# A change to a kernel

A Trainium2 kernel in raw Bass. Each change is traced through the code before it is run; then its result is given, and at the end why.

## The inputs

From the reference program:

~~~python
kernel_name = 'mk_gnn_ffn_d1_gnn_r8_dd4e93'
~~~

The reference program's inputs, by name, type and shape:

~~~text
x: float32 [6250, 256]
src: int32 [100000]
dst: int32 [100000]
edge_weight: float32 [100000]
L0_gnn_W1: float32 [256, 256]
L0_gnn_b1: float32 [256]
L0_gnn_W2: float32 [256, 256]
L0_gnn_b2: float32 [256]
L0_gnn_gamma: float32 [256]
L0_gnn_beta: float32 [256]
L0_ffn_gate_w: float32 [256, 8]
L0_ffn_gate_b: float32 [8]
L0_ffn_W1: float32 [8, 256, 512]
L0_ffn_b1: float32 [8, 512]
L0_ffn_W2: float32 [8, 512, 256]
L0_ffn_b2: float32 [8, 256]
~~~

## The kernel

This version passes the check below. Parts that the changes do not touch are left out, as marked.

~~~python
from contextlib import ExitStack, contextmanager
import concourse.bass as bass
from concourse import mybir
F32 = mybir.dt.float32
I32 = mybir.dt.int32
BF16 = mybir.dt.bfloat16
ALU = mybir.AluOpType
ACT = mybir.ActivationFunctionType
AX_X = mybir.AxisListType.X
P = 128
CH = 7
GT = 14
OH = 8
WIN = 448
DG = 16
BG = 4
RW = 256
HALO = 48
MAXIN = 40
DQ = 7
KEY = 8192
ASLOTS = 7
# ... lines 23 to 36 left out
        base, before = self.n, self.steps
# ... lines 38 to 42 left out
def gnn_ffn(nc, x, src, dst, edge_weight, g_W1, g_b1, g_W2, g_b2, g_gamma, g_beta,
# ... lines 44 to 46 left out
    NX, _, H = e_W1.shape
    KC = D // P
# ... lines 49 to 51 left out
    NP = NT * P
    NCH = NT // CH
    ET = -(-E // (P * 2 * GT)) * 2 * GT
    NG = ET // GT
    RB = -(-(ET + 2 * GT) // P)
    EC = RB * P
# ... lines 58 to 61 left out
    FT = (2 * N + NX * (P - 1)) // P
    assert NT == NCH * CH and NP == NW * WIN and EFULL == RB - 1 and ET % (2 * OH) == 0 and KC == 2
    NB = DG // BG
    DT = DG * GT
    DR = DT * P // RW
    BW = BG * P
    CELLS = NB * NP * BW
    UNITS = NB * NT
    PACE = GT * P * N // E
# ... lines 71 to 76 stand in the diff
    y_tab = [nc.dram_tensor(f"conv{n}_rows", (NP, D), F32, kind="Internal").ap() for n in range(2)]
    rows_x = nc.dram_tensor("rows_for_experts", (NP + P, D + 4), F32, kind="Internal").ap()
    with ExitStack() as ctx:
# ... lines 80 to 84 left out
        ACC = sb("ACC", KC * NP)
        arena = sb("arena", NX * (KC * H + HC * D))
        acc = ACC[:, :].rearrange("p (c n) -> p c n", c=KC)
# ... lines 88 to 92 left out
        G = arena[:, 0:at]
        S = arena[:, at:at + 2 * GT * P]
        eqw = arena[:, at:at + 8 * RW]
        wsum = arena[:, at + 8 * RW:at + 9 * RW]
        cell, hop = [arena[:, at + (9 + n) * RW:at + (9 + n) * RW + DT] for n in range(2)]
# ... lines 98 to 100 left out
        early_at = [A_in] + [G[:, h * GT * D:(h + 1) * GT * D] for h in range(2)]
# ... lines 102 to 106 left out
        cell_at, spare_at = [arena[:, rows_at + n * DT:rows_at + (n + 1) * DT] for n in range(2)]
# ... lines 108 to 131 left out
        eq8 = early(8 * (HALO + RW), BF16)
        had8 = early(8 * RW, BF16)
        had, had_f = early(RW, BF16), early(RW)
# ... lines 135 to 144 left out
        T8 = NT * NX
# ... lines 146 to 165 left out
        dstT, wT, dst_rel = [edge_cols[:, n * EC:(n + 1) * EC] for n in (1, 2, 3)]
        ring = edge_cols[:, 0:2 * CH * D]
# ... lines 168 to 174 left out
        ident, before, ones, not_pad = [sb(n, P) for n in ("ident", "before", "ones", "not_pad")]
# ... lines 176 to 182 left out
        gw = sb("gw", KC * NX)
# ... lines 184 to 190 left out
        mean_b, scale_b = sb("mean_b", D), sb("scale_b", D)
# ... lines 192 to 194 left out
        cell_i, cell_w = mean_b[:, 0:DT].bitcast(I32), scale_b[:, 0:DT]
# ... lines 196 to 203 left out
        def bank(b, cols, n=1):
            return psum[:, b:b + n, :].rearrange("p b f -> p (b f)")[:, 0:cols]
        ld_edges, ld_const, ld_exp = sem("ld_edges"), sem("ld_const"), sem("ld_exp")
        ld_x = [sem(f"ld_x{n}") for n in range(NCH)]
# ... lines 208 to 219 left out
        ld_rows, cells_at = sem("ld_rows"), sem("cells_at")
        pairs_summed, pairs_turned, cells_set = sem("pairs_summed"), sem("pairs_turned"), sem("cells_set")
        filled = [sem(f"filled{n}") for n in range(NB)]
        paired = [sem(f"paired{n}") for n in range(NB)]
        a_in = [sem(f"a_in{n}") for n in range(ASLOTS)]
        early_in = [sem(f"early_in{n}") for n in range(3)]
        dense_used, dense_added = sem("dense_used"), sem("dense_added")
# ... lines 227 to 237 left out
        ln_ready, lb_ready, lb_used = [sem(n) for n in ("ln_ready", "lb_ready", "lb_used")]
        ln2_set = sem("ln2_set")
        n_ready, n_turned, n_copied, logit_done = [sem(n) for n in ("n_ready", "n_turned", "n_copied", "logit_done")]
# ... lines 241 to 250 left out
        added_out = [sem(f"added_out{n}") for n in range(4)]
        xs_in = [sem(f"xs_in{n}") for n in range(XSLOTS // 2)]
        w1_in = [sem(f"w1_in{n}") for n in range(4)]
# ... lines 254 to 268 stand in the diff
        def finished(g):
            return NT if g == NG else max(0, min(NT, (PACE * g - SLACK) // P))
        def blocks_under(t):
            g = next(g for g in range(NG + 1) if finished(g) > t)
            under = [d for d in range(min(g, DG)) if PACE * d + SLACK + P > P * t]
            return under[-1] // BG + 1 if under else 0
        def finish_of(layer):
            plan = units_of(layer)
            ends = [next((k for k, (n, m) in enumerate(plan) if n + m >= (b + 1) * NT), GG - 1) for b in range(NB)]
            ends = [-1 if (b + 1) * NT <= BEFORE[layer] else e for b, e in enumerate(ends)]
            free = []
            for t in range(NT):
                g = next(g for g in range(NG + 1) if finished(g) > t)
                blocks = NB if layer == 0 else blocks_under(t)
                free.append(max(g - DG + 1, ends[blocks - 1] + 1 if blocks else 0, 0))
# ... lines 284 to 290 stand in the diff
                while n < NT and len(mine) < most and free[order[n]] <= k:
                    mine.append(n)
# ... lines 293 to 295 left out
        FINISH = [finish_of(layer) for layer in range(2)]
        SLOT_CH = [(NCH + 1) // 2, NCH // 2]
        FFN_TURNS = (FT - 2) // XSLOTS
        Y_DVE = 4
        def sliding(row, at, n, step, width):
            a = row[:, at:at + 1]
            return bass.AP(a.tensor, a.offset, [a.ap[0], [step, n], [1, width]])
# ... lines 303 to 312 left out
        def turned(j):
            return bank((0, 1, 3, 4, 5, 6, 7)[j], D)
        def hot_parts(c):
            rows = slice(c * CH, (c + 1) * CH)
# ... lines 317 to 323 left out
        with nc.Block() as block:
            @block.sync
            def _(sp):
# ... lines 327 to 337 left out
                for a, r in ((src, src_h), (dst, dst_h)):
                    rows = a[0:(DR + 1) * RW].rearrange("(p e) -> p e", e=RW)
                    sp.dma_start(r[0:DR, HALO:HALO + RW], rows[0:DR, :]).then_inc(ld_rows, 16)
                    sp.dma_start(r[0:DR, HALO + RW:RH], rows[1:DR + 1, 0:HALO]).then_inc(ld_rows, 16)
                    sp.dma_start(r[1:DR, 0:HALO], rows[0:DR - 1, RW - HALO:RW]).then_inc(ld_rows, 16)
                rows = edge_weight[0:DR * RW].rearrange("(p e) -> p e", e=RW)
                sp.dma_start(w_h[0:DR, HALO:HALO + RW], rows).then_inc(ld_rows, 16)
                sp.dma_start(w_h[0:DR - 1, HALO + RW:RH], rows[1:DR, 0:HALO]).then_inc(ld_rows, 16)
# ... lines 346 to 356 left out
                for b in range(NB):
                    sp.dma_start(pairs[b * NP * BW:(b + 1) * NP * BW, :].rearrange("(p r c) o -> p r (c o)", p=P, c=D),
                                 zeros[:, :].unsqueeze(1).broadcast_to([P, NP * BW // (P * D), D])).then_inc(filled[b], 16)
# ... lines 360 to 363 left out
                def load_early():
                    for q in range(BEFORE[0] // ASLOTS):
                        n = q * ASLOTS
                        if n % NT == 0:
                            sp.wait_ge(paired[n // NT], 16 * BG * GT)
                        if q >= 3:
                            sp.wait_ge(dense_used, (q - 2) * ASLOTS)
                        sp.dma_start(early_at[(q + 2) % 3].rearrange("p (u c) -> p u c", c=BW),
                                     pairs[n * P * BW:(n + ASLOTS) * P * BW, :].rearrange("(u p c) o -> p u (c o)", p=P, c=BW)
                                     ).then_inc(early_in[(q + 2) % 3], 16)
                def load_pairs(layer):
                    for n in range(BEFORE[layer], UNITS):
                        m = layer * UNITS + n
                        u = m % ASLOTS
                        if layer == 0 and n % NT == 0:
                            sp.wait_ge(paired[n // NT], 16 * BG * GT)
                        sp.wait_ge(dense_used, m - ASLOTS + 1)
                        sp.dma_start(A_in[:, u * BW:(u + 1) * BW],
                                     pairs[n * P * BW:(n + 1) * P * BW, :].rearrange("(p c) o -> p (c o)", c=BW)
                                     ).then_inc(a_in[u], 16)
                for c in range(NCH):
# ... lines 385 to 393 left out
                with sp.If(general == 0):
                    load_pairs(1)
                    sp.wait_ge(dense_used, 2 * UNITS)
# ... lines 397 to 400 left out
                sp.dma_start(X[TAIL:P, (NT - 1) * D:NT * D], zeros[TAIL:P, :]).then_inc(ld_x[NCH - 1], 16)
# ... lines 402 to 418 left out
                def first_weights(n):
# ... lines 420 to 422 left out
                    sp.dma_start(w1s[:, n % 4 * KC * H:(n % 4 + 1) * KC * H].rearrange("p (c h) -> p c h", c=KC),
                                 e_W1[bass.ds(e, 1), :, :].rearrange("e (c p) h -> p (e c) h", p=P)).then_inc(w1_in[n % 4], 16)
# ... lines 425 to 432 left out
            def _(pool):
# ... lines 434 to 453 left out
                g.iota(spare_at, [[P, DT]], base=0, channel_multiplier=1,
                       allow_small_or_imprecise_dtypes=True).then_inc(cells_at, 1)
# ... lines 456 to 460 left out
                pool.sem_inc(gen_turn, 1)
                pool.wait_ge(pads_set, 5)
# ... lines 463 to 475 stand in the diff
                    for n in range(2):
                        pool.wait_ge(y_stored[n], 16 * SLOT_CH[n] * (layer + 1))
                    with pool.If(general == 0):
                        for k in range(GG):
                            if k >= 2:
                                pool.wait_ge(summed, GG * layer + k - 1)
                            elif layer == 0:
                                pool.wait_ge(dense_used, BEFORE[0] - (2 - k) * ASLOTS)
                            for j in range(GT):
                                n, t = k % 2 * GT + j, (DG + k) * GT + j
                                pool.indirect_dma_start(
                                    G[:, n * D:(n + 1) * D], None, y_tab[layer],
                                    bass.IndirectOffsetOnAxis(srcT[:, t:t + 1], 0)).then_inc(gathered[n // 2], 16)
                    with pool.Else():
                        with pool.Fori(0, ET) as i:
                            pool.wait_ge(gen_staged, i + (ET * layer + 1))
                            take_turn(gen_turn, i + (ET * layer + 1))
                            pool.indirect_dma_start(
                                G[:, 0:D], None, y_tab[layer],
# ... lines 495 to 500 stand in the diff
                        g.tensor_tensor(a, a, bet[:, :], ALU.add).then_inc(lb_ready, 1)
                pool.wait_ge(logit_done, 1)
# ... lines 503 to 507 left out
                for c in range(NCH):
# ... lines 509 to 513 left out
                for c in range(1, 2 * NCH, 2):
                    rows, at, node = hot_parts(c)
                    pool.wait_ge(hot_at, c + 1)
                    g.tensor_tensor(node[:, :, 1], at.rearrange("p n t -> p t n"),
                                    tile_b[:, rows].unsqueeze(2).broadcast_to([P, CH, FT]), ALU.mult).then_inc(hot_tile, 1)
# ... lines 519 to 521 left out
                pool.wait_ge(total_set, 16 * (NCH + 1))
                def gather(n):
# ... lines 524 to 527 left out
                    pool.indirect_dma_start(xs[:, u * DX:(u + 1) * DX], None, rows_x,
                                            bass.IndirectOffsetOnAxis(slot_i[:, n:n + 1], 0)).then_inc(xs_in[u // 2], 16)
# ... lines 530 to 549 left out
            def _(act):
# ... lines 551 to 590 left out
                for i, t in enumerate(FINISH[1][0]):
# ... lines 592 to 596 left out
                    a.activation(ln[:, (i % 2) * D:(i % 2 + 1) * D].rearrange("p (c n) -> p c n", c=KC),
                                 acc[:, :, t * P:(t + 1) * P], ACT.Square).then_inc(sq_ready, 1)
                def norm_x(c):
                    act.wait_ge(ld_x[c], 80 if c == NCH - 1 else 32)
# ... lines 601 to 606 left out
                def copy_turned(c):
                    for j in range(CH):
                        q = c * CH + j
                        act.wait_ge(n_turned, q + 1)
                        a.activation(acc[:, :, q * P:(q + 1) * P], turned(j).rearrange("p (c n) -> p c n", c=KC),
                                     ACT.Copy).then_inc(n_copied, 1)
# ... lines 613 to 615 left out
                a.activation(sd_b, scale_b[:, :], ACT.Sqrt).then_inc(sd_set, 1)
                norm_x(1)
                for c in range(NCH):
                    tiles = slice(c * CH, (c + 1) * CH)
                    act.wait_ge(var_set, c + 4)
                    a.activation(rstd[:, tiles], rstd[:, tiles], ACT.Sqrt).then_inc(sd_set, 1)
                    if c:
                        copy_turned(c - 1)
                    act.wait_ge(ln2_set, c + 1)
                    for q in range(c * CH, (c + 1) * CH):
                        a.activation(acc[:, :, q * P:(q + 1) * P],
                                     X[:, q * D:(q + 1) * D].rearrange("p (c n) -> p c n", c=KC), ACT.Identity,
# ... lines 628 to 634 stand in the diff
                    if c >= 2:
                        act.wait_ge(xn_stored[c % 2], 16 * (c // 2))
                    for j in range(CH):
# ... lines 638 to 676 left out
            def _(dve):
# ... lines 678 to 680 left out
                v.memset(src_row[:, last0:EC], 0).then_inc(pads_set, 1)
                v.memset(dst_row[:, last0:EC], N - 1).then_inc(pads_set, 1)
                v.memset(w_row[:, last0:EC], 0.0).then_inc(pads_set, 1)
                v.memset(X[:, (NT - 1) * D:NT * D], 0.0).then_inc(pads_set, 1)
                v.memset(zeros[:, :], 0.0).then_inc(pads_set, 1)
                v.memset(src_h[:, 0:HALO], -1).then_inc(pads_set, 1)
                v.memset(dst_h[:, 0:HALO], -1).then_inc(pads_set, 1)
                v.memset(w_h[:, HALO + RW:RH], 0.0).then_inc(pads_set, 1)
# ... lines 689 to 695 left out
                v.tensor_copy(dstT[:, :], bank(0, EC, 2)).then_inc(dstT_set, 1)
# ... lines 697 to 721 left out
                chain(v.tensor_tensor(eqw[0:DR, 0:RW], first[:, HALO:HALO + RW],
                                      first[:, HALO + MAXIN + 1:HALO + MAXIN + 1 + RW], ALU.is_equal))
                chain(v.tensor_reduce(bad2[0:DR, 1:2], eqw[0:DR, 0:RW], AX_X, ALU.max))
                chain(v.tensor_scalar(bad2[0:DR, 2:3], bad2[0:DR, 0:1], float(2 ** 24 - KEY), bad2[0:DR, 1:2],
# ... lines 726 to 728 left out
                chain(v.tensor_scalar(bad[:, 0:1], bank(6, 1), 0.5, None, ALU.is_gt))
                v.tensor_copy(flag_i[:, 0:1], bad[:, 0:1]).then_inc(flag_set, 1)
                dve.wait_ge(edges_turned, 2)
# ... lines 732 to 771 stand in the diff
                tiles2 = tile_f[:, :].rearrange("p (g s) -> p g s", s=2)
                v.tensor_copy(tiles2[:, :, 0], tile_i[:, :])
# ... lines 774 to 776 left out
                v.tensor_tensor(second[:, 0:ET].rearrange("p (g t) -> p g t", t=GT),
                                dint[:, 0:ET].bitcast(F32).rearrange("p (g t) -> p g t", t=GT),
                                tiles2[:, :, 0:1].broadcast_to([P, NG, GT]), ALU.subtract)
                chain(v.tensor_copy(w_part[0], wT[:, :]))
                chain(v.tensor_tensor(w_rest, wT[:, :], w_part[0], ALU.subtract))
# ... lines 782 to 793 left out
                with dve.If(general == 0):
                    with dve.Fori(0, NG // (2 * DQ)) as i:
                        for h in range(2):
                            dve.wait_ge(oh_free, i * 2 + (h + 1))
                            v.tensor_copy(sums[:, bass.ds(i * (12 * DQ) + h * 6 * DQ, 6 * DQ)], bank(2 + h, 6 * DQ))
                            for q in range(h * DQ, (h + 1) * DQ):
                                v.tensor_copy(w_group[:, q * 6 * GT:(q + 1) * 6 * GT],
                                              w_split[:, bass.ds(i * (12 * DQ * GT) + q * 6 * GT, 6 * GT)])
                                v.tensor_tensor(lob[:, q * GT * P:(q + 1) * GT * P].rearrange("p (n t) -> p n t", t=GT),
                                                iota_b.rearrange("p (n t) -> p n t", t=GT),
                                                lo_b[:, bass.ds(i * (2 * DQ * GT) + q * GT, GT)].unsqueeze(1).broadcast_to(
                                                    [P, P, GT]), ALU.is_equal).then_inc(lob_ready, 1)
# ... lines 806 to 814 left out
                    v.tensor_scalar(tile_is[0:2 * NG, :], iota[0:2 * NG, 0:NT], tile_col[0:2 * NG, 0:1], None,
                                    ALU.is_equal).then_inc(deg_spread, 1)
                with dve.Else():
                    gen_chain(v.tensor_copy(dst_lo[:, :], dst_lo[:, :].bitcast(I32)))
                    gen_chain(v.tensor_copy(dst_hi[:, :], dint[:, :].bitcast(F32)))
                    with dve.Fori(0, ET // (2 * OH)) as i:
                        for h in range(2):
                            dve.wait_ge(oh_free, i * 2 + (h + 1))
                            for j in range(OH):
# ... lines 824 to 827 left out
                                v.tensor_scalar(HI[:, n * NT:(n + 1) * NT], iota[:, 0:NT], dst_hi[:, bass.ds(t, 1)],
                                                wT[:, bass.ds(t, 1)], ALU.is_equal, ALU.mult).then_inc(hi_ready, 1)
# ... lines 830 to 888 left out
                def set_shift(chain):
                    t = FINISH[1][0][0]
                    rows = acc[:, :, t * P:(t + 1) * P]
# ... lines 892 to 907 left out
                def aggregate(layer):
# ... lines 909 to 917 left out
                    with dve.If(general == 0):
# ... lines 919 to 936 left out
                        def add_group(k):
                            at = base_of(DG + k)
                            dve.wait_ge(summed, GG * layer + k + 1)
                            dve.wait_ge(added, GG * layer + k)
# ... lines 941 to 961 left out
                        dve.wait_ge(added, GG * (layer + 1))
                        v.memset(dscr[:, :], 0.0).then_inc(agg_done, 1)
                        finish_rest(layer, NT - len(FINISH[layer][2]), chain_fast)
                    with dve.Else():
                        with gen_chain.loop(ET, 1) as i:
                            v.tensor_copy(gstg[:, 0:1], srcT[:, bass.ds(i, 1)]).then_inc(gen_staged, 1)
                            gen_chain(v.tensor_scalar(dcol[:, :], offs[:, :], dstT[:, bass.ds(i, 1)], None, ALU.add))
                            for w in range(NW):
                                v.tensor_scalar(S[:, 0:WIN], iota[:, :], dcol[:, w:w + 1], wT[:, bass.ds(i, 1)],
                                                ALU.is_equal, ALU.mult).then_inc(gen_s, 1)
# ... lines 972 to 983 left out
                chain(v.scalar_tensor_tensor(out=scale_b[:, :], in0=bank(7, D), scalar=1.0 / N, in1=scale_b[:, :],
                                             op0=ALU.mult, op1=ALU.subtract))
                chain(v.tensor_scalar(scale_b[:, :], scale_b[:, :], 0.0, BN_EPS, ALU.max, ALU.add))
                v.tensor_copy(dscr[:, :], zeros[:, 0:1]).then_inc(var_set, 1)
                dve.wait_ge(sd_set, 3)
                chain(v.reciprocal(scale_b[:, :], sd_b))
                chain(v.tensor_tensor(scale_b[:, :], scale_b[:, :], gam[:, :], ALU.mult))
                chain(v.tensor_tensor(mean_b[:, :], mean_b[:, :], scale_b[:, :], ALU.mult))
                v.tensor_tensor(bet[:, :], bet[:, :], mean_b[:, :], ALU.subtract).then_inc(bn_set, 1)
                for c in range(NCH):
# ... lines 994 to 1004 stand in the diff
                    xc = X[:, c * CH * D:(c + 1) * CH * D]
                    chain(v.scalar_tensor_tensor(out=xc, in0=ring[:, n0:n0 + CH * D], scalar=0.0, in1=xc,
# ... lines 1007 to 1019 left out
                    v.scalar_tensor_tensor(out=nmr[:, tiles], in0=mean[:, tiles], scalar=-1.0, in1=rstd[:, tiles],
                                           op0=ALU.mult, op1=ALU.mult).then_inc(ln2_set, 1)
                def by_tile(ap):
                    return ap[:, :].rearrange("p (t e) -> p t e", e=NX)
                def per_tile(ap):
                    return ap[:, :].unsqueeze(2).broadcast_to([P, NT, NX])
                def per_expert(ap):
# ... lines 1027 to 1032 stand in the diff
                v.tensor_tensor(by_tile(prob), by_tile(prob), per_tile(red), ALU.subtract).then_inc(lmax_set, 1)
                dve.wait_ge(exp_done, 1)
                chain(v.tensor_reduce(red[:, :], by_tile(prob), AX_X, ALU.add))
                chain(v.reciprocal(cw1[:, :], red[:, :]))
                tt(by_tile(prob), by_tile(prob), per_tile(cw1), ALU.mult)
                for sel, cw in ((sel1, cw1), (sel2, cw2)):
                    chain(v.tensor_reduce(cw[:, :], by_tile(prob), AX_X, ALU.max))
                    tt(by_tile(sA), by_tile(prob), per_tile(cw), ALU.is_equal)
                    tt(by_tile(sA), by_tile(sA), per_expert(rank8), ALU.mult)
# ... lines 1042 to 1054 left out
                v.tensor_tensor(by_tile(prob), by_tile(sA), per_tile(valid), ALU.mult).then_inc(member_set, 1)
# ... lines 1056 to 1088 left out
                for c in range(2 * NCH):
                    if c >= 2:
                        dve.wait_ge(hot_used, c - 1)
                    rows, at, node = hot_parts(c)
# ... lines 1093 to 1120 left out
                def take_in(j, u):
# ... lines 1122 to 1127 left out
                    for k in range(2):
                        w = u * DX + D + 2 * k
                        v.tensor_scalar(wab[:, u % 2 * 2 + k:u % 2 * 2 + k + 1], xs[:, w + 1:w + 2], texp_f[:, bass.ds(j, 1)],
                                        xs[:, w:w + 1], ALU.is_equal, ALU.mult).then_inc(row_weights, 1)
# ... lines 1132 to 1135 left out
                def ffn_step(j, u):
# ... lines 1137 to 1143 left out
                    v.tensor_tensor(yb[:, (u % 2) * D:(u % 2 + 1) * D], bank(4 + u % 2, D),
                                    b2e[:, bass.ds(e * D, D)], ALU.add).then_inc(yb_ready, 1)
# ... lines 1146 to 1149 left out
            def _(pe):
# ... lines 1151 to 1153 left out
                def turn_edges(n, rows):
                    for b in range(RB):
                        ins = m.transpose(bank(2 * n, EC, 2)[:, b * P:(b + 1) * P], rows[:, b * P:(b + 1) * P], ident[:, :])
# ... lines 1157 to 1162 left out
                pe.wait_ge(edge_f, 2)
                turn_edges(2, src_rowf)
                pe.wait_ge(bad_set, 1)
# ... lines 1166 to 1177 stand in the diff
                    with pe.Fori(0, NG // (2 * DQ)) as i:
                        for h in range(2):
                            for r in range(DQ):
# ... lines 1181 to 1190 left out
                    m.transpose(bank(1, P)[0:2 * NG, :], tile_f[:, :], ident[:, :]).then_inc(deg_turned, 1)
# ... lines 1192 to 1226 left out
                def mean_of_first():
                    t = FINISH[1][0][0]
                    pe.wait_ge(lin_used, NT + 1)
                    m.matmul(bank(4 + (NT + 1) % 2, D).rearrange("p (c n) -> p c n", c=KC), ones[:, :],
                             acc[:, :, t * P:(t + 1) * P], start=True, stop=True).then_inc(first_mean, 1)
# ... lines 1232 to 1239 left out
                def aggregate(layer):
# ... lines 1241 to 1252 left out
                    with pe.If(general == 0):
                        def unit(n, table):
                            b, t = divmod(n, NT)
                            if t == 0 and b + NB * layer:
                                pe.wait_ge(dense_added, BG * (NB * layer + b))
                            for c in range(KC):
                                ins = m.matmul(bank(6 + c, BW), X[:, t * D + c * P:t * D + (c + 1) * P], table,
                                               start=(t == 0), stop=(t == NT - 1))
                            return ins
                        def dense(n):
                            mm = layer * UNITS + n - BEFORE[0]
                            u = mm % ASLOTS
                            pe.wait_ge(a_in[u], mm // ASLOTS * 16 + 16)
                            unit(n, A_in[:, u * BW:(u + 1) * BW]).then_inc(dense_used, 1)
                        if layer == 0:
                            for n in range(3):
                                turn_set(n)
                            sets, batches = 3, BEFORE[0] // ASLOTS
                            for q in range(batches):
                                pe.wait_ge(early_in[(q + 2) % 3], q // 3 * 16 + 16)
                                for u in range(ASLOTS):
                                    ins = unit(q * ASLOTS + u, early_at[(q + 2) % 3][:, u * BW:(u + 1) * BW])
                                    if q == batches - 1:
                                        ins.then_inc(dense_used, 1)
                                    elif u == ASLOTS - 1:
                                        ins.then_inc(dense_used, ASLOTS)
                                    if u % 3 == 2 and sets < SETS:
# ... lines 1280 to 1282 left out
                        for k, (first_unit, units) in enumerate(units_of(layer)):
                            if GG * layer + k >= 2:
                                pe.wait_ge(added, GG * layer + k - 1)
                            for j in range(GT):
                                n = k % 2 * GT + j
                                pe.wait_ge(s_ready, GG * GT * layer + k * GT + j + 1)
                                if j % 2 == 0:
                                    pe.wait_ge(gathered[n // 2], 32 * (GG // 2 * layer + k // 2 + 1))
# ... lines 1291 to 1294 left out
                                    ins.then_inc(summed, 1)
                                for d in range(units * j // GT, units * (j + 1) // GT):
# ... lines 1297 to 1304 stand in the diff
                                    linear(layer, i)
                        pe.wait_ge(added, GG * (layer + 1))
                        pe.wait_ge(dense_added, DG * (layer + 1))
                        linear_rest(layer, NT - len(FINISH[layer][2]))
# ... lines 1309 to 1330 left out
                def by_half(ap):
                    return ap.rearrange("p (c n) -> p c n", c=KC)
                pe.wait_ge(z_added, NT)
                add_up(acc_sum, ones, by_half(z_sum), first=True)
                add_up(acc_sum, not_pad, acc[:, :, (NT - 1) * P:NT * P], last=True).then_inc(sum_done, 1)
                pe.wait_ge(sq_used, NT)
# ... lines 1337 to 1356 stand in the diff
                m.matmul(bank(4, T8), ones[:, :], prob[:, :], start=True, stop=True).then_inc(rank_done, 1)
                for c in range(2 * NCH):
# ... lines 1359 to 1367 left out
                m.matmul(bank(3, 8), ident[:, :], zeros[:, 0:8], start=True, stop=True).then_inc(slots_done, 1)
                pe.wait_ge(b1_turned, 2)
                pe.wait_ge(ld_exp, 16 * NX)
# ... lines 1371 to 1430 left out
~~~

## The check

Each version is built for the chip and then run in the instruction-level simulator with its race detector on. The run must end, and the outputs must be finite and agree with the reference within bounds. A version can fail by a data race, a semaphore race, a deadlock, NaN or inf, wrong values, a read of memory that it has not written, or a refusal by the build. The simulator fills memory that was never written with NaN and refuses most reads of bytes that still belong to an earlier tile. The race detector takes semaphore waits and drains, with what follows from them, as order. Queue order serves between TensorE's matmuls and transposes, except in the row-tile case below; on another engine it does not order a compute instruction's write after an earlier compute instruction's read, whatever the distance. It also counts as data races, when nothing orders them, two engines on one PSUM bank and 32-partition quadrant, reads included; two matmuls from different row tiles of one tiling mode into one bank and quadrant; and two Pool instructions in which different Q7 cores both read or both write the same 16 partitions, the cores being counted from each operand's start partition. A wait on an engine's compute instruction covers its earlier compute instructions. Most reads of SBUF or PSUM bytes last written under another tensor's name are refused, padding included.

## Change 1, to the kernel above

~~~diff
--- before.py
+++ after.py
@@ -71,6 +71,8 @@
     GG = NG - DG
     assert NG % (2 * DQ) == 0 and DQ * GT * P <= 2 * GT * D + 2 * GT * P + ASLOTS * BG * P
     RH = HALO + RW + HALO
+    HW = RW // 2
+    assert HW == P
     assert NB * BG == DG and DR * RW == DT * P and DR <= P and UNITS % ASLOTS == 0 and GG % 2 == 0
     assert CELLS + DT * P < 2 ** 24 and MAXIN % 8 == 0 and MAXIN < HALO
     pairs = nc.dram_tensor("pair_weights", (CELLS + DT * P, 1), F32, kind="Internal").ap()
@@ -254,15 +256,16 @@
         f_turned, f_copied, h_done, h_act, o_done, ys_ready = [sem(n) for n in ("f_turned", "f_copied", "h_done", "h_act", "o_done", "ys_ready")]
         LOADS = 9
         ROW_LOADS = 8
-        BEFORE = (77, 0)
+        BEFORE = (63, 0)
         assert BEFORE[0] % ASLOTS == 0 and NT % ASLOTS == 0 and (UNITS - BEFORE[0]) % ASLOTS == 0
         SETS = -(-NT // 4)
-        PER_GROUP = (5, 5)
+        PER_GROUP = ((5, 1), (16, 3))
         TURN_LAG = 3
         def units_of(layer):
             n, plan = BEFORE[layer], []
             for g in range(GG):
-                m = min(PER_GROUP[layer], UNITS - n) if g < GG - 1 else UNITS - n
+                up, per = PER_GROUP[layer]
+                m = min(BEFORE[layer] + (g + 1) * up // per, UNITS) - n if g < GG - 1 else UNITS - n
                 plan.append((n, m))
                 n += m
             return plan
@@ -284,7 +287,7 @@
             order = sorted(range(NT), key=lambda t: (0 if layer == 0 else min(free[t], GG), t))
             groups, n = [], 0
             for k in range(GG):
-                most = 1 if layer == 1 and n == 0 else 2 if k in ends else 3
+                most = 1 if layer == 1 and n == 0 else 2 if k in ends else 4 - layer
                 if layer == 1 and n == 1 and groups[-1]:
                     most = 0
                 mine = []
@@ -463,13 +466,14 @@
                 pool.wait_ge(flag_set, 1)
                 general = pool.value_load(flag_i[0:1, 0:1], min_val=0, max_val=1)
                 with pool.If(general == 0):
-                    pool.wait_ge(cells_set, 1)
-                    for t in range(DT):
-                        b = t // (BG * GT)
-                        if t % (BG * GT) == 0:
-                            pool.wait_ge(filled[b], 16)
-                        pool.indirect_dma_start(pairs, bass.IndirectOffsetOnAxis(cell_i[:, t:t + 1], 0),
-                                                cell_w[:, t:t + 1], None).then_inc(paired[b], 16)
+                    for b in range(NB):
+                        pool.wait_ge(filled[b], 16)
+                        for h in range(2):
+                            pool.wait_ge(cells_set, h + 1)
+                            for r in range(b * BG * GT // 2, (b + 1) * BG * GT // 2):
+                                t = h * DR + r
+                                pool.indirect_dma_start(pairs, bass.IndirectOffsetOnAxis(cell_i[:, t:t + 1], 0),
+                                                        cell_w[:, t:t + 1], None).then_inc(paired[b], 16)
                 pool.wait_ge(src_ready, 1)
                 pool.wait_ge(sc_set, 1)
                 for layer in range(2):
@@ -495,6 +499,10 @@
                                 bass.IndirectOffsetOnAxis(gstg[:, 0:1], 0)).then_inc(gen_gathered, 16)
                 pool.wait_ge(bn_set, 1)
                 for c in range(NCH):
+                    for t in range(c * CH, (c + 1) * CH if c else 0):
+                        rows = acc[:, :, t * P:(t + 1) * P]
+                        g.tensor_tensor(rows, rows, scale_b[:, :].rearrange("p (c n) -> p c n", c=KC),
+                                        ALU.mult).then_inc(lb_ready, 1)
                     for j in range(CH):
                         pool.wait_ge(ln_ready, c * CH + j + 1)
                         a = slot(c % 2 * CH + j)
@@ -628,7 +636,6 @@
                                      bias=nmr[:, q:q + 1], scale=rstd[:, q:q + 1]).then_inc(n_ready, 1)
                     if c + 2 < NCH:
                         norm_x(c + 2)
-                copy_turned(NCH - 1)
                 act.wait_ge(lmax_set, 1)
                 a.activation(prob[:, :], prob[:, :], ACT.Exp).then_inc(exp_done, 1)
                 def expert_rows(c):
@@ -732,40 +739,46 @@
                 chain(v.tensor_copy(wT[:, :], bank(2, EC, 2)))
                 dve.wait_ge(edges_turned, 3)
                 v.tensor_copy(srcT[:, :], bank(4, EC, 2)).then_inc(src_ready, 1)
-                SPAN = HALO + RW
-                same = eq8[0:DR, :].rearrange("p (d i) -> p d i", d=8)
-                wsame = eqw[0:DR, :].rearrange("p (d i) -> p d i", d=8)
+                SPAN = HALO + HW
+                same = eq8[0:DR, 0:8 * SPAN].rearrange("p (d i) -> p d i", d=8)
+                wsame = eqw[0:DR, 0:8 * HW].rearrange("p (d i) -> p d i", d=8)
                 key, wrow = key_h[0:DR, :], w_h[0:DR, :]
-                had3 = had8[0:DR, :].rearrange("p (d i) -> p d i", d=8)
-                for c in range(MAXIN // 8):
-                    d0 = 8 * c + 1
-                    chain(v.tensor_tensor(same, key[:, 0:SPAN].unsqueeze(1).broadcast_to([DR, 8, SPAN]),
-                                          sliding(key, d0, 8, 1, SPAN), ALU.is_equal))
-                    v.tensor_tensor(wsame, same[:, :, HALO:SPAN], sliding(wrow, HALO + d0, 8, 1, RW), ALU.mult)
-                    chain(v.tensor_tensor(had3[:, 0:4], sliding(eq8[0:DR, :], HALO - d0, 4, SPAN - 1, RW),
-                                          sliding(eq8[0:DR, :], HALO - d0 + 4 * (SPAN - 1), 4, SPAN - 1, RW), ALU.max))
-                    v.tensor_tensor(had3[:, 4:6], had3[:, 0:2], had3[:, 2:4], ALU.max)
-                    chain(v.tensor_tensor(wsame[:, 0:4], wsame[:, 0:4], wsame[:, 4:8], ALU.add))
-                    v.tensor_tensor(had3[:, 6], had3[:, 4], had3[:, 5], ALU.max)
-                    chain(v.tensor_tensor(wsame[:, 0:2], wsame[:, 0:2], wsame[:, 2:4], ALU.add))
-                    v.tensor_tensor(had[0:DR, :], had3[:, 6], had3[:, 6] if c == 0 else had[0:DR, :], ALU.max)
-                    chain(v.tensor_tensor(wsame[:, 0], wsame[:, 0], wsame[:, 1], ALU.add))
-                    chain(v.tensor_tensor(wsum[0:DR, :], wsame[:, 0], wrow[:, HALO:SPAN] if c == 0 else wsum[0:DR, :],
-                                          ALU.add))
-                v.tensor_copy(had_f[0:DR, :], had[0:DR, :]).then_inc(pairs_summed, 1)
-                dve.wait_ge(cells_at, 1)
-                chain(v.scalar_tensor_tensor(out=cell, in0=bank(4, EC, 2)[:, 0:DT], scalar=float(BW),
-                                             in1=dst_rel[:, 0:DT], op0=ALU.mult, op1=ALU.add))
-                chain(v.scalar_tensor_tensor(out=cell, in0=cell_at, scalar=float(P), in1=cell, op0=ALU.mult, op1=ALU.add))
-                chain(v.scalar_tensor_tensor(out=hop, in0=spare_at, scalar=float(CELLS), in1=cell,
-                                             op0=ALU.add, op1=ALU.subtract))
-                dve.wait_ge(pairs_turned, 1)
-                turned4 = bank(0, 2 * 2 * DR).rearrange("p (x h r) -> p x r h", x=2, h=2)
-                v.tensor_copy(cell_w.rearrange("p (r h) -> p r h", h=2), turned4[:, 1])
-                chain(v.tensor_tensor(hop.rearrange("p (r h) -> p r h", h=2), hop.rearrange("p (r h) -> p r h", h=2),
-                                      turned4[:, 0], ALU.mult))
-                chain(v.tensor_tensor(cell, cell, hop, ALU.add))
-                v.tensor_copy(cell_i, cell).then_inc(cells_set, 1)
+                had3 = had8[0:DR, 0:8 * HW].rearrange("p (d i) -> p d i", d=8)
+                def by_half(ap, h):
+                    return ap.rearrange("p (r h) -> p h r", h=2)[:, h]
+                for h in range(2):
+                    o = h * HW
+                    had_h, wsum_h = had[0:DR, o:o + HW], wsum[0:DR, o:o + HW]
+                    for c in range(MAXIN // 8):
+                        d0 = 8 * c + 1
+                        chain(v.tensor_tensor(same, key[:, o:o + SPAN].unsqueeze(1).broadcast_to([DR, 8, SPAN]),
+                                              sliding(key, o + d0, 8, 1, SPAN), ALU.is_equal))
+                        v.tensor_tensor(wsame, same[:, :, HALO:SPAN], sliding(wrow, o + HALO + d0, 8, 1, HW), ALU.mult)
+                        chain(v.tensor_tensor(had3[:, 0:4], sliding(eq8[0:DR, :], HALO - d0, 4, SPAN - 1, HW),
+                                              sliding(eq8[0:DR, :], HALO - d0 + 4 * (SPAN - 1), 4, SPAN - 1, HW), ALU.max))
+                        v.tensor_tensor(had3[:, 4:6], had3[:, 0:2], had3[:, 2:4], ALU.max)
+                        chain(v.tensor_tensor(wsame[:, 0:4], wsame[:, 0:4], wsame[:, 4:8], ALU.add))
+                        v.tensor_tensor(had3[:, 6], had3[:, 4], had3[:, 5], ALU.max)
+                        chain(v.tensor_tensor(wsame[:, 0:2], wsame[:, 0:2], wsame[:, 2:4], ALU.add))
+                        v.tensor_tensor(had_h, had3[:, 6], had3[:, 6] if c == 0 else had_h, ALU.max)
+                        chain(v.tensor_tensor(wsame[:, 0], wsame[:, 0], wsame[:, 1], ALU.add))
+                        chain(v.tensor_tensor(wsum_h, wsame[:, 0], wrow[:, HALO + o:HALO + o + HW] if c == 0 else wsum_h,
+                                              ALU.add))
+                    v.tensor_copy(had_f[0:DR, o:o + HW], had_h).then_inc(pairs_summed, 1)
+                    if h == 0:
+                        dve.wait_ge(cells_at, 1)
+                    cells = slice(h * DR, (h + 1) * DR)
+                    chain(v.scalar_tensor_tensor(out=cell[:, cells], in0=by_half(bank(4, EC, 2)[:, 0:DT], h), scalar=float(BW),
+                                                 in1=by_half(dst_rel[:, 0:DT], h), op0=ALU.mult, op1=ALU.add))
+                    chain(v.scalar_tensor_tensor(out=cell[:, cells], in0=by_half(cell_at, h), scalar=float(P),
+                                                 in1=cell[:, cells], op0=ALU.mult, op1=ALU.add))
+                    chain(v.scalar_tensor_tensor(out=hop[:, cells], in0=by_half(spare_at, h), scalar=float(CELLS),
+                                                 in1=cell[:, cells], op0=ALU.add, op1=ALU.subtract))
+                    dve.wait_ge(pairs_turned, h + 1)
+                    v.tensor_copy(cell_w[:, cells], bank(h, 2 * DR)[:, DR:2 * DR])
+                    chain(v.tensor_tensor(hop[:, cells], hop[:, cells], bank(h, 2 * DR)[:, 0:DR], ALU.mult))
+                    chain(v.tensor_tensor(cell[:, cells], cell[:, cells], hop[:, cells], ALU.add))
+                    v.tensor_copy(cell_i[:, cells], cell[:, cells]).then_inc(cells_set, 1)
                 v.tensor_scalar(dst_lo[:, :].bitcast(I32), dint[:, :], P - 1, None, ALU.bitwise_and)
                 v.tensor_scalar(dst_hi[:, :].bitcast(I32), dint[:, :], P.bit_length() - 1, None, ALU.logical_shift_right)
                 chain(v.tensor_scalar(tile_i[:, :], base_i[:, :], P.bit_length() - 1, None, ALU.logical_shift_right))
@@ -994,11 +1007,12 @@
                     n0 = c % 2 * CH * D
                     l3 = tile3(ring[:, n0:n0 + CH * D])
                     conv = [acc[:, k, c * CH * P:(c + 1) * CH * P].rearrange("p (t n) -> p t n", n=P) for k in range(KC)]
-                    for k in range(KC):
-                        ins = v.tensor_tensor(conv[k], conv[k], scale_b[:, k * P:(k + 1) * P].unsqueeze(1).broadcast_to(
-                            [P, CH, P]), ALU.mult)
-                    chain(ins)
-                    dve.wait_ge(lb_ready, CH * (c + 1))
+                    if c == 0:
+                        for k in range(KC):
+                            ins = v.tensor_tensor(conv[k], conv[k], scale_b[:, k * P:(k + 1) * P].unsqueeze(1).broadcast_to(
+                                [P, CH, P]), ALU.mult)
+                        chain(ins)
+                    dve.wait_ge(lb_ready, CH * (2 * c + 1))
                     for k in range(KC):
                         ins = v.tensor_tensor(l3[:, :, k * P:(k + 1) * P], l3[:, :, k * P:(k + 1) * P], conv[k], ALU.add)
                     chain(ins)
@@ -1027,6 +1041,11 @@
                     return ap[:, :].unsqueeze(1).broadcast_to([P, NT, NX])
                 def tt(o, i0, i1, op):
                     chain(v.tensor_tensor(o, i0, i1, op))
+                for j in range(CH):
+                    q = (NCH - 1) * CH + j
+                    dve.wait_ge(n_turned, q + 1)
+                    v.tensor_copy(acc[:, :, q * P:(q + 1) * P], turned(j).rearrange("p (c n) -> p c n", c=KC)
+                                  ).then_inc(n_copied, 1)
                 dve.wait_ge(logit_done, 1)
                 tt(by_tile(prob), bank(2, T8).rearrange("p (t e) -> p t e", e=NX), per_expert(gb), ALU.add)
                 chain(v.tensor_reduce(red[:, :], by_tile(prob), AX_X, ALU.max))
@@ -1166,12 +1185,12 @@
                 m.matmul(bank(6, 1), ones[:, :], bad[:, 3:4], start=True, stop=True).then_inc(bad_sum, 1)
                 pe.wait_ge(flag_set, 1)
                 general = pe.value_load(flag_i[0:1, 0:1], min_val=0, max_val=1)
-                pe.wait_ge(pairs_summed, 1)
-                for x, rows in enumerate((had_f[0:DR, :], wsum[0:DR, :])):
-                    for h in range(2):
-                        ins = m.transpose(bank(0, 2 * 2 * DR)[:, (2 * x + h) * DR:(2 * x + h + 1) * DR],
-                                          rows[:, h * P:(h + 1) * P], ident[0:DR, 0:DR])
-                ins.then_inc(pairs_turned, 1)
+                for h in range(2):
+                    pe.wait_ge(pairs_summed, h + 1)
+                    for x, rows in enumerate((had_f[0:DR, :], wsum[0:DR, :])):
+                        ins = m.transpose(bank(h, 2 * DR)[:, x * DR:(x + 1) * DR], rows[:, h * P:(h + 1) * P],
+                                          ident[0:DR, 0:DR])
+                    ins.then_inc(pairs_turned, 1)
                 pe.wait_ge(ld_const, 16 * 10)
                 m.transpose(bank(6, NX * HC), b1rows[0:NX * HC, 0:P], ident[0:NX * HC, 0:NX * HC]).then_inc(b1_turned, 1)
                 with pe.If(general == 0):
@@ -1297,8 +1316,8 @@
                                     dense(first_unit + d)
                                 if layer == 1 and k and j == 2 and 0 in FINISH[1][1][k - 1]:
                                     mean_of_first()
-                                if j % 4 == 2 and j // 4 < len(FINISH[layer][1][k]):
-                                    i = FINISH[layer][1][k][j // 4]
+                                if j % 3 == 2 and j // 3 < len(FINISH[layer][1][k]):
+                                    i = FINISH[layer][1][k][j // 3]
                                     blocks = NB if layer == 0 else blocks_under(FINISH[1][0][i])
                                     if DG * layer + blocks:
                                         pe.wait_ge(dense_added, DG * layer + BG * blocks)
@@ -1337,20 +1356,26 @@
                 add_up(acc_sq, ones, by_half(sq_sum), first=True)
                 add_up(acc_sq, not_pad, by_half(ln[:, ((NT - 1) % 2) * D:((NT - 1) % 2 + 1) * D]),
                        last=True).then_inc(sum_done, 1)
+                def turn_normed(c, j):
+                    q = c * CH + j
+                    pe.wait_ge(n_ready, q + 1)
+                    if c:
+                        pe.wait_ge(n_copied, q - CH + 1)
+                    for k in range(KC):
+                        ins = m.transpose(turned(j)[:, k * P:(k + 1) * P], acc[:, k, q * P:(q + 1) * P], ident[:, :])
+                    ins.then_inc(n_turned, 1)
+                def gate(q):
+                    pe.wait_ge(n_copied, q + 1)
+                    for k in range(KC):
+                        m.matmul(bank(2, T8)[:, q * NX:(q + 1) * NX], acc[:, k, q * P:(q + 1) * P],
+                                 gw[:, k * NX:(k + 1) * NX], start=(k == 0), stop=(k == KC - 1))
                 for c in range(NCH):
-                    for j in range(CH):
-                        q = c * CH + j
-                        pe.wait_ge(n_ready, q + 1)
-                        if c:
-                            pe.wait_ge(n_copied, q - CH + 1)
-                        for k in range(KC):
-                            ins = m.transpose(turned(j)[:, k * P:(k + 1) * P], acc[:, k, q * P:(q + 1) * P], ident[:, :])
-                        ins.then_inc(n_turned, 1)
-                    for q in range(c * CH, (c + 1) * CH):
-                        pe.wait_ge(n_copied, q + 1)
-                        for k in range(KC):
-                            m.matmul(bank(2, T8)[:, q * NX:(q + 1) * NX], acc[:, k, q * P:(q + 1) * P],
-                                     gw[:, k * NX:(k + 1) * NX], start=(k == 0), stop=(k == KC - 1))
+                    lag = 2 if c == NCH - 1 else CH
+                    for j in range(CH + lag):
+                        if j < CH:
+                            turn_normed(c, j)
+                        if j >= lag:
+                            gate(c * CH + j - lag)
                 m.matmul(bank(3, 8), ident[:, :], zeros[:, 0:8], start=True, stop=True).then_inc(logit_done, 1)
                 pe.wait_ge(member_set, 1)
                 m.matmul(bank(3, T8), before[:, :], prob[:, :], start=True, stop=True)
~~~

### Trace

1. The diff, hunk by hunk.
 - Constants: `HW = RW // 2`, with an assert.
 - `BEFORE` goes from (77, 0) to (63, 0). `PER_GROUP` becomes a rational rate, and `most` in layer 0 rises to 4.
 - Pool scatter: loops b, h, r with `cells_set >= h + 1`; columns of `cell_i`/`cell_w` are h*DR + r.
 - Pool layer norm: CH multiplies of `acc` by `scale_b` for each c >= 1, each with `lb_ready`.
 - ACT: the last `copy_turned` is dropped.
 - DVE pair search: split into halves, in `eq8`, `eqw`, `had8`, `wsum`, `cell`, `hop`, banks 0 and 1, `pairs_summed`, `pairs_turned`, `cells_set`.
 - DVE: the `conv` multiply only at c == 0, the `lb_ready` wait is CH*(2c+1), and seven copies of `turned(j)` are added with `n_copied`.
 - PE: pair transposes per half, `j % 3` in place of `j % 4`, and turns and gates interleaved with a lag.

2. Pair geometry. DT = 16*14 = 224, DR = 224*128/256 = 112, SPAN = 48+128 = 176. For h=1 the highest key index is 128+175+40 = 343, below RH = 352. `same[d,i]` compares key[o+i] with key[o+i+d0+d]. The `had` view starts at HALO-d0 and steps SPAN-1 = 175 per d, which lands on element d*176 + 48-d0-d, the earlier partner. The indexing is right in both halves.

3. Does the column order agree? Old t = 2r+h; new column h*112+r. `by_half` reads stride 2, so edge tile 2r+h lands in that column. Pool for b=0 takes r 0..27, for b=3 r 84..111, both halves: 56 scatters per block, the old tiles 56b..56b+55. `paired[b]` still reaches 16*56. Closed.

4. Can DVE h=1 disturb h=0 data in use? PE reads `wsum`/`had_f` columns 0..127 while DVE writes 128..255. Pool DMAs read cell columns 0..111 while DVE writes 112..223. Reuse of `same`, `wsame` and `had3` follows the chained `wsum` add. PE writes bank 0, then bank 1 only after `pairs_summed >= 2`, and DVE reads each after `pairs_turned`. The earlier `dstT` copy from banks 0 and 1 is an earlier DVE instruction than the one waited for. No overlap is left.

5. Early batches, `BEFORE[0]` = 63, so q runs 0..8 in `range(BEFORE[0] // ASLOTS)`. The buffer is `early_at[(q + 2) % 3]`, with `early_at = [A_in] + [G half 0, G half 1]`. Each batch is 7*512 = 3584 columns, which equals GT*D = 14*256 with D = KC*P = 256.
 - q=0: index 2, G half 1. q=1: index 0, A_in. q=2: index 1, G half 0.
 - q=6: index 2, half 1, units 42..48.
 - q=7: index 0, A_in, units 49..55.
 - q=8: index 1, half 0, units 56..62.
 With 77 there were 11 batches: q=8 in half 0, q=9 in half 1, q=10 in A_in. The rotation of the last three has moved.

6. Does A_in stay safe for `load_pairs`? First m=63, u=0, wait `dense_used >= 57`. The last early user of A_in is q=7, ending at 56. `dense` waits on mm//7*16+16 with mm from 0. Closed.

7. Does G stay safe for the gathers? Pool at layer 0, k=0 executes `pool.wait_ge(dense_used, BEFORE[0] - (2 - k) * ASLOTS)`, that is 63-14 = 49, then indirect DMAs write `G[:, n * D:(n + 1) * D]` with n = 0..13: half 0. `dense_used` reaches 49 when batch q=6 ends. The batch in half 0 is q=8, whose last matmul brings 63. Under 77 the wait was 63, exactly the end of q=8. For k=1 the wait is 56 and half 1 needs only 49, which holds.

8. Is there another wait that orders k=0 behind batch 8? The SP load of q=8 waits `dense_used >= 42`, so it may be writing half 0 when Pool passes at 49. Pool does not wait on `early_in[1]`. Pool's other waits printed ahead of the gather include `y_stored`, the stores of the layer's rows. The dense units read those rows from X over all t within the first block, so nothing printed makes that store depend on units 56..62. For k=0 neither branch waits on `summed`. PE reads half 0 in batch 8 after `early_in[1] >= 8//3*16+16 = 48`, without waiting for the gathers. So SP's DMA write and PE's reads of half 0 are unordered against Pool's DMA writes. The Trainium skill's DMA page says DMAs on shared engines are not ordered and that only the completion semaphore orders them. The gap follows the open suspicion to a fault.

9. `lb_ready`. With 7 adds plus 7 multiplies per later chunk: after chunk 0 it is 7, after chunk 1 it is 21 = 7*(2+1). Pool's multiplies come after `bn_set`, and DVE waits for the adds that follow them. The count agrees.

10. `n_copied` now has two incrementing engines. For the middle chunks the lag is CH, so PE finishes `gate` of the chunk, which waits for all ACT copies before it, before turning the last chunk. DVE's increments follow `n_turned` of that chunk, so they come after ACT's. `turned` uses banks 0, 1 and 3 to 7, while the gate writes bank 2, so DVE reads meet no PE write in their bank before the copy: the last chunk turns each bank once. Closed.

11. `j % 3` gives issue points j = 2, 5, 8, 11: four, which fits `most` = 4. The unit plan ends at `UNITS - n` in the last group, so every unit is issued.

12. Weighing. The pair split, the `lb_ready` count and the `n_copied` hand-over all close. The Pool wait for 49 at k=0 does not cover batch 8, which sits in the very half of G that is gathered. This missing edge exists on every schedule, and a race detector meets it even if timing happened to spare the values. Overwritten weights would be a later consequence. The forecast is a data race on G.

Verdict before the run: it fails with a data race (chance of passing: 5 in 100).

### Result

The version failed with a data race.

~~~text
RaceCondition: Single-core race (core 0)
WRITE(arena) without proper synchronization with prior op WRITE(arena) that updates early_in1 to 48, but this WRITE only waited on early_in1 >= 32. Both are SDMA packets (numbered per (queue, engine) ring, over the whole run, in the order their producers registered them): prior is packets on HWDGE queue of SP (qSPDynamicHW) engines 0,1,2,3,4,5,6,7,8,9,10,11,12,13,14,15 (#46 on engine 0); current is packets on SWDGE queue 0 (qPoolDynamic) engines 0,1,2,3,4,5,6,7,8,9,10,11,12,13,14,15 (#224 on engine 0): different DMA queues, and nothing but a waited semaphore orders packets across queues. Remed [cut]
Prior Instruction I-136 :  SP DMACopy wait:S[dense_used]>=42 out=[dt.float32@arena_set:[[16384, 128], [512, 7], [1, 512]]] in=[dt.float32@pair_weights_set+3670016:[[512, 128], [65536, 7], [1, 512]]] queue=qSPDynamicHW mode=Copy oob_is_err=True cce_op=AluOpType.bypass single_packet=False ant_dge_precooked=True  update:S[early_in1]+=16
Current Instruction I-3185 :  PL DMACopy out=[dt.float32@arena_set:[[16384, 128], [1, 256]]] in=[dt.float32@conv0_rows_set:[[256, 6272], [1, 256]], dt.int32@edge_cols_set+224:[[3584, 128], [1, 1]], R[Pool_last_index_3183]] queue=qPoolDynamic mode=Copy oob_is_err=True cce_op=AluOpType.bypass single_packet=False ant_dge_precooked=False  update:S[gathered0]+=16
~~~

## Trying a fix

Steps 7 and 8 found it: SP's I-136, waiting `dense_used` >= 42, lifts `early_in1` to 48, while Pool's I-3185 has only >= 32 covered through its wait for 49. The k=0 gather needs batch 8's end, 63; waiting on `BEFORE[0]` supplies it whatever the rotation.

~~~diff
--- before.py
+++ after.py
@@ -485,5 +485,5 @@
                                 pool.wait_ge(summed, GG * layer + k - 1)
                             elif layer == 0:
-                                pool.wait_ge(dense_used, BEFORE[0] - (2 - k) * ASLOTS)
+                                pool.wait_ge(dense_used, BEFORE[0])
                             for j in range(GT):
                                 n, t = k % 2 * GT + j, (DG + k) * GT + j
~~~

At 63 all nine early batches have been read, and PE read batch 8 only after `early_in[1]` reached 48, so the gathers into both halves of G follow the loads and the reads. No printed PE wait before 63 needs a gather, so no cycle appears. The remaining risk is a second fault hidden behind this race, in the new unit rates, the split pair search or the left-out lines; the printed hand-overs close, which weighs for a pass. Chance of passing: 84 in 100.

The patched version passed the check.

The pass confirms that a Pool wait for 63 orders the gathers behind the early loads and reads, and the check found no second fault; the patched version was not run on a chip. The patch cures the fault. The k=1 wait adds nothing behind the k=0 wait. It gives up the overlap of the first gathers with batches 7 and 8; by the printed waits, a rotation that puts batch 6 in half 0, batch 7 in half 1 and batch 8 in `A_in` would keep it, but whether the regions are free for the first loads in that order rests on left-out lines.

## Why change 1 failed

Pool's gather may overwrite half 0 of G only after a wait that covers, directly or through other waits, the last load of that half by SP and its last read by PE. The Trainium skill's DMA page gives the ground of the first half: the ordering a kernel author has between DMAs is the completion semaphore; here, with the load on SP's queue and the gather on Pool's, the gather's write needs a wait that covers the load's completion, directly or through other waits. Before the change, 11 batches made the same expression 63, the end of q=8 in half 0, while q=9 used half 1 and q=10 `A_in`.

A chip could be harmed (not run): gathered rows and pair weights can overwrite each other, and batch 8 may multiply wrong weights.

The trace in hindsight. The forecast was right, by the real cause. Step 7 decided it, with the rotation placed in step 5, and step 8 supplied the SP load that the message names. The result settles step 8's doubt whether an unprinted wait, such as one behind `y_stored`, orders the gather after that load: none does. The patched version leaves the lines of steps 2 to 4 and 9 to 11 as they were and passes, so the simulator accepts the pair split, the `lb_ready` counts, the `n_copied` hand-over and the `j % 3` issue points.

To carry over. When a change alters the number of batches that rotate through shared regions, recompute which region each of the last batches uses, and check every wait derived from the batch total against the last user of the region it releases.
